# A change to a kernel

A Trainium2 kernel in raw Bass. Each change is traced through the code before it is run; then its result is given, and at the end why.

## The inputs

From the reference program:

~~~python
kernel_name = 'mk_recurrent_d1_jaxref_r8_50cd53'
~~~

The reference program's inputs, by name, type and shape:

~~~text
L0_attn_hidden_states: float32 [8, 512, 128]
L0_attn_Wq: float32 [256, 128]
L0_attn_bq: float32 [256]
L0_attn_Wk: float32 [256, 128]
L0_attn_bk: float32 [256]
L0_attn_Wv: float32 [256, 128]
L0_attn_bv: float32 [256]
L0_attn_Wo: float32 [128, 256]
L0_attn_bo: float32 [128]
L0_ffn_wq: float32 [128, 128]
L0_ffn_wk: float32 [128, 128]
L0_ffn_wv: float32 [128, 128]
L0_ffn_wp: float32 [128, 128]
L0_ffn_wo: float32 [128, 128]
L0_ffn_ln1_g: float32 [128]
L0_ffn_ln1_b: float32 [128]
L0_ffn_ln2_g: float32 [128]
L0_ffn_ln2_b: float32 [128]
L0_ffn_sel_w: float32 [128, 32]
L0_ffn_keys: float32 [32, 128, 128]
L0_ffn_values: float32 [32, 128, 128]
~~~

## The kernel

This version passes the check below. Parts that the changes do not touch are left out, as marked.

~~~python
from contextlib import ExitStack
import concourse.bass as bass
from concourse import mybir
F32 = mybir.dt.float32
FR = mybir.dt.float32r
U32 = mybir.dt.uint32
ALU = mybir.AluOpType
ACT = mybir.ActivationFunctionType
X = mybir.AxisListType.X
P = 128
B, S = 8, 512
T = S // P
H, HD = 16, 8
E, TOPK = 32, 4
NF = 59
RF = 2 * NF
RQ = RF + HD
RK = RQ + 1
QH = 4
NQ = H // QH
CE = S // P
NC = E // CE
USLOTS = 3
PSLOTS = 8
EPS = 1e-5
HEAD_SCALE = float(HD) ** -0.5
MAIN_SCALE = float(P) ** -0.5
SCORE_AT = 11
GUARD_AT = -14
TURN_AT = -20
NT = H * T
NT1 = QH * T
TICKS = SCORE_AT + NT + 10
MAIN_SCORE, MAIN_OUT = 0, 12
STATS1, MEAN1, NORM1, STATS2, MEAN2, NORM2, XN, Z, Y, VM, MG0, QK, MG1, V, MG2 = range(15)
FRONT_AT = {STATS1: 56, MEAN1: 57, NORM1: 58, STATS2: 59, MEAN2: 60, NORM2: 61, XN: 63, Z: 65, Y: 67, VM: 69}
MG3, MAIN_ROW = 1, 4
QUAD_AT = 5
PRE = 6
DENOM, INVERT = 1, (2, 3, 8, 10)
CUT = INVERT[-1] + 1
MULTIPLY, ADD = 7, 8
HCUT = ADD + 1
KEEP = 37
LAG = 3
def position_constants():
    import numpy as np
    freq = 1.0 / 10000.0 ** (np.arange(0, P, 2) / P)
    keep = 44
    n = NF - keep
    nodes2 = freq[keep] ** 2 * (1 + np.cos((2 * np.arange(n) + 1) * np.pi / (2 * n))) / 2
    nodes = np.sqrt(nodes2)
    low = freq[keep:]
    lag = np.array([[np.prod([(f * f - nodes2[m]) / (nodes2[k] - nodes2[m]) for m in range(n) if m != k])
                     for f in low] for k in range(n)])
    span = np.zeros((P, 2 * NF))
    for k in range(keep):
        span[k, k] = span[P // 2 + k, NF + k] = 1.0
    span[keep:P // 2, keep:NF] = (lag * low[None, :] / nodes[:, None]).T
    span[P // 2 + keep:, NF + keep:] = lag.T
    f = np.concatenate([freq[:keep], nodes])
    at = f[:, None] * np.arange(S)[None, :]
    sin, cos = np.sin(at), np.cos(at)
    swapped = np.concatenate([span[:, NF:], span[:, :NF]], axis=1)
    f32 = np.float32
    return {
        "c_span": np.concatenate([span, swapped], axis=1).astype(f32),
        "c_cos": np.concatenate([cos, cos]).astype(f32),
        "c_sin": np.concatenate([sin, -sin]).astype(f32),
        "c_key": np.concatenate([sin, cos]).astype(f32),
        "c_ident": np.eye(P, dtype=f32),
        "c_pick": np.concatenate([np.eye(E), np.eye(E)]).astype(f32),
        "c_iota": np.tile(np.arange(E, dtype=f32), (P, TOPK)),
    }
def build(nc, x, Wq, bq, Wk, bk, Wv, bv, Wo, bo, wq, wk, wv, wp, wo, ln1_g, ln1_b, ln2_g, ln2_b,
          sel_w, keys, values, c_span, c_cos, c_sin, c_key, c_ident, c_pick, c_iota, out):
    spill = nc.dram_tensor("spill", (4, P, S), F32, kind="Internal").ap()
    spill_w = nc.dram_tensor("spill_w", (2, P, 2 * RF), F32, kind="Internal").ap()
    low_keys = nc.dram_tensor("low_keys", (P, NC, S), F32, kind="Internal").ap()
    low_vals = nc.dram_tensor("low_vals", (P, NC, S), F32, kind="Internal").ap()
    spill_row = nc.dram_tensor("spill_row", (NQ, QH * T, P), F32, kind="Internal").ap()
    spill_main = nc.dram_tensor("spill_main", (T, P), F32, kind="Internal").ap()
    with ExitStack() as ctx:
        def sb(name, shape, dt=F32):
            return ctx.enter_context(nc.sbuf_tensor(name, shape, dt))
        def ps(name, shape, dt=F32):
            return ctx.enter_context(nc.psum_tensor(name, shape, dt))
        def sem(name):
            return ctx.enter_context(nc.semaphore(name))
        ident = sb("ident", [P, P])
        rot_a = sb("rot_a", [P, 2, S])
        rot_b = sb("rot_b", [P, 2, S])
        xres = sb("xres", [P, T, P])
        key_table = xres[0:RF, :, :].rearrange("p t d -> p (t d)")
        halves = [(rot_a, rot_b)[n // 4][:, n // 2 % 2, (n % 2) * 2 * P:(n % 2 + 1) * 2 * P] for n in range(6)]
        WqA, WkA, WvA, WoT = (v.rearrange("p (c n) -> p c n", c=2) for v in halves[0:4])
# ... lines 97 to 132 left out
        u_hi = sb("u_hi", [P, USLOTS, QH, S], FR)
        u_lo = sb("u_lo", [P, USLOTS, QH, S], FR)
        w_hi, w_lo = u_lo[:, 0, 0, 0:2 * RF], u_lo[:, 0, 1, 0:2 * RF]
        def keys_lo(e):
            return u_lo[:, 1, e // CE % QH, e % CE * P:(e % CE + 1) * P]
        def vals_lo(e):
            return u_lo[:, 2, e // CE % QH, e % CE * P:(e % CE + 1) * P]
        vals_low_stage = u_hi[:, 0:2, :, :].rearrange("p u g i -> p (u g) i")
        keys_low_stage = u_lo[:, 1:3, :, :].rearrange("p u g i -> p (u g) i")
        q_hi, q_lo, k_hi, k_lo = (prob[:, 3 + n, :].bitcast(FR) for n in range(4))
        k_hi4 = sb("k_hi4", [P, USLOTS, QH, S], FR)
# ... lines 144 to 151 left out
        rmain = sb("rmain", [P, T])
        oT = sb("oT", [P, S])
        rhead = sb("rhead", [P, T, QH])
        attn = sb("attn", [P, T, H, HD])
        attnT = oT
        src2 = sb("src2", [P, T, P])
        res = sb("res", [P, T, P])
        x2T = rot_a[:, 0, :]
        sel = sb("sel", [P, T, E])
# ... lines 161 to 163 left out
        topf = sb("topf", [P, T, 8])
        hit = attn[:, :, :, :].rearrange("p t h d -> p (t h d)").rearrange("p (t k e) -> p t k e", t=T, k=TOPK)
        gate = sb("gate", [P, T, E])
        pick32 = gate[0:2 * E, 0, :]
# ... lines 168 to 171 left out
        x2_hi, x2_lo = u_hi[:, 1, 3, :], u_hi[:, 2, 3, :]
        moeT = oT
        ps_turn = ps("ps_turn", [P, 2, S])
        ps_guard = ps("ps_guard", [P, 2, S])
# ... lines 176 to 178 left out
        names = ("w_in x_in setup_pe setup_dve w_spilled w_turned dve_order xn_ready z_ready xnT_ps zT_ps xnT_ready "
                 "xfT_ready proj_ps proj_hi proj_done y_ready qk_spilled q_turned kq0 kq1 kq2 kq3 turn_ps rot_done "
                 "u_sum u_hi_done u_lo_done guard_ps max_done maxT_ps maxT_done row_out row_in score_ps exp_done pv_done "
                 "oT_done oTT_ps attn_done mg_ps mmax_done mmaxT_ps mmaxT_done mainrow_out mainrow_in main_done attnT_ps "
                 "attnT_ready wo_ps src2_ready z2T_ps vm_done x2T_ready x2_hi_done x2_lo_done hid_hi_done hid_lo_done keys_in vals_in0 vals_in1 vals_in2 vals_in3 weights_hi weights_lo low_spilled keys_lo_in3 keys_lo_in4 keys_lo_in5 keys_lo_in6 keys_lo_in7 vals_lo_in3 vals_lo_in4 vals_lo_in5 vals_lo_in6 vals_lo_in7 logit_ps logit_ready esel_done gate_ready gateT_ps gateT_hi gateT_done "
                 "hid_ps relu_done gsel_ps hg_done moe_done moeT_ready moeTT_ps fvar_ready fvar_eps frstd_ready bvar_ready bvar_eps brstd_ready final_ready silu_in esig_done batch_done stored half_set x_free scaled multiplied inverted xn_kept memset_done").split()
        s = {n: sem(n) for n in names}
        s_vals_in = [s[f"vals_in{i}"] for i in range(NC // 2)]
        s_kq = [s[f"kq{i}"] for i in range(NQ)]
        per = dict(x_in=16, xn_ready=1, z_ready=1, xnT_ps=1, zT_ps=1, xnT_ready=1, xfT_ready=1,
                   proj_ps=6, proj_hi=2, proj_done=3, y_ready=1, qk_spilled=64, q_turned=16 * 12, kq=64,
                   turn_ps=2 * H, rot_done=2 * H, u_sum=H, u_hi_done=H, u_lo_done=H, guard_ps=NT, max_done=NT,
                   maxT_ps=NQ, maxT_done=NQ, row_in=16 * NQ, row_out=16 * NQ, mainrow_out=16, score_ps=NT + T, exp_done=NT + T, pv_done=NQ * T + T,
                   oT_done=NQ, oTT_ps=NQ, attn_done=NQ, mg_ps=T, mmax_done=T + 1, mmaxT_ps=1, mmaxT_done=1,
                   mainrow_in=16, main_done=1, attnT_ps=1, attnT_ready=1, wo_ps=1, src2_ready=1, z2T_ps=1,
                   x2T_ready=1, x2_hi_done=1, x2_lo_done=1, hid_hi_done=E, hid_lo_done=E, lo_in=16, logit_ps=1, logit_ready=1, esel_done=1, gate_ready=1, gateT_ps=1, gateT_hi=1, gateT_done=1,
                   hid_ps=E, relu_done=E, gsel_ps=E, hg_done=E, moe_done=E, moeT_ready=1, moeTT_ps=1,
                   final_ready=1, fvar_ready=2, fvar_eps=2, frstd_ready=2, bvar_ready=1, bvar_eps=1, brstd_ready=1, vm_done=2, silu_in=1, esig_done=1, batch_done=1, stored=16, x_free=1, inverted=T, scaled=1, multiplied=1, xn_kept=1)
        FLINK, NLINK = 3 + (MAIN_OUT < CUT), 18
        NW = 28 * 16
        block = ctx.enter_context(nc.Block())
        def main_slot(jb):
            return jb
        def guard_bank(n):
            return 1 if n < NT1 else n % 2
        mg_bank = (ps_guard[:, 0, :], ps_guard[:, 1, :], ps_turn[:, 1, :], ps_turn[:, 0, :])
        def bank_of(n):
            return n % 2
        def pslot(n):
            return (n + T) % PSLOTS
        @block.sync
        def _(eng):
            def load(dst, src):
                eng.dma_start(dst, src).then_inc(s["w_in"], 16)
# ... lines 213 to 243 left out
            def low_weights(b):
                for c in range(QH, NC):
                    for done, dst, src, name in (("hid_ps", 1, low_keys, "keys_lo_in"),
                                                 ("moe_done", 2, low_vals, "vals_lo_in")):
                        eng.wait_ge(s[done], b * per[done] + CE * (c - QH + 1))
                        eng.dma_start(u_lo[:, dst, c % QH, :].bitcast(F32), src[:, c, :])\
                            .then_inc(s[f"{name}{c}"], 16)
            def quad_rows(q, parts):
                for dst, part in parts:
                    src = spill[part].rearrange("(q g d) i -> q d g i", g=QH, d=HD)[q]
                    eng.dma_start(dst[RF:RQ, q % USLOTS, :, :].bitcast(F32), src).then_inc(s_kq[q], 16)
            def guard_row(b, q):
                def wait(name, k):
                    eng.wait_ge(s[name], b * per[name] + k)
                wait("maxT_done", q + 1)
                eng.dma_start(spill_row[q], rowmaxT[:, q % 2, :].bitcast(F32)).then_inc(s["row_out"], 16)
                wait("row_out", 16 * (q + 1))
                eng.dma_start(u_hi[RQ:RK, q % USLOTS, :, :].bitcast(F32),
                              spill_row[q].rearrange("(o g t) i -> o g (t i)", o=1, g=QH)).then_inc(s["row_in"], 16)
            def front(b, beside):
                def wait(name, k):
                    eng.wait_ge(s[name], b * per[name] + k)
                wait("proj_done", 2)
                for n, src in enumerate((q_hi, q_lo, k_hi, k_lo)):
                    eng.dma_start(spill[n], src.bitcast(F32)).then_inc(s["qk_spilled"], 16)
                wait("qk_spilled", 64)
                for g in range(QH):
                    for r, part in enumerate((0, 1, 0)):
                        src = spill[part].rearrange("(q g d) i -> g d q i", g=QH, d=HD)[g]
                        eng.dma_start(turn_q[32 * g + HD * r:32 * g + HD * (r + 1), :, :].bitcast(F32), src)\
                           .then_inc(s["q_turned"], 16)
                quad_rows(0, ((u_hi, 0), (u_lo, 1), (k_hi4, 2), (k_lo4, 3)))
                for q in range(1, USLOTS):
                    quad_rows(q, ((k_hi4, 2), (k_lo4, 3)))
                if beside:
                    low_weights(b - 1)
                wait("mmaxT_done", 1)
                eng.dma_start(spill_main, mainrowT[:, :].bitcast(F32)).then_inc(s["mainrow_out"], 16)
                if beside:
                    eng.wait_ge(s["moe_done"], b * per["moe_done"])
                wait("mainrow_out", 16)
                eng.dma_start(mainrow.bitcast(F32), spill_main.rearrange("(o t) i -> o (t i)", o=1))\
                    .then_inc(s["mainrow_in"], 16)
                for q in range(1, USLOTS):
                    quad_rows(q, ((u_hi, 0), (u_lo, 1)))
                guard_row(b, 0)
            def batch(b, more):
                def wait(name, k):
                    eng.wait_ge(s[name], b * per[name] + k)
                guard_row(b, 1)
                wait("score_ps", T + NT1)
                quad_rows(NQ - 1, ((u_hi, 0), (u_lo, 1), (k_hi4, 2), (k_lo4, 3)))
                guard_row(b, 2)
                if more:
                    wait("x_free", 1)
                    load_x(b + 1)
                wait("score_ps", T + 2 * NT1)
                eng.dma_start(u_lo[:, 1, :, :].bitcast(F32), low_keys[:, 0:QH, :])\
                    .then_inc(s[f"keys_lo_in{QH - 1}"], 16)
                guard_row(b, 3)
                wait("score_ps", T + 3 * NT1)
                eng.dma_start(u_lo[:, 2, :, :].bitcast(F32), low_vals[:, 0:QH, :])\
                    .then_inc(s[f"vals_lo_in{QH - 1}"], 16)
                if more:
                    front(b + 1, True)
                else:
                    low_weights(b)
                wait("batch_done", 2)
                eng.dma_start(out[b].rearrange("(t p) d -> p t d", p=P), res[:, :, :]).then_inc(s["stored"], 16)
            def load_x(b):
                eng.dma_start(xin[:, :, :], x[b].rearrange("(t p) d -> p t d", p=P)).then_inc(s["x_in"], 16)
            for c in range(0, NC, 2):
                eng.wait_ge(s["weights_lo"], c + 2)
                eng.dma_start(prob[:, c:c + 2, :].rearrange("p c (e h) -> p (c e) h", h=P),
                              values[CE * c:CE * c + 2 * CE].rearrange("e h d -> h e d"))\
                    .then_inc(s_vals_in[c // 2], 16)
            eng.dma_start(low_keys, keys_low_stage.bitcast(F32)).then_inc(s["low_spilled"], 16)
            eng.wait_ge(s["weights_lo"], 2 * NC)
            eng.dma_start(low_vals, vals_low_stage.bitcast(F32)).then_inc(s["low_spilled"], 16)
            eng.wait_ge(s["low_spilled"], 32)
            front(0, False)
            with eng.Fori(0, B - 1) as b:
                batch(b, True)
            batch(B - 1, False)
            eng.wait_ge(s["stored"], 16 * (B + 1))
        @block.tensor
        def _(eng):
            mm, tr = eng.matmul, eng.transpose
            eng.wait_ge(s["w_in"], NW)
            for c in range(2):
                tr(ps_turn[:, 0, c * P:(c + 1) * P], WoA[:, c * P:(c + 1) * P], ident[:, :])
            tail = mm(ps_turn[:, 1, 0:2 * RF], wpF, span, start=True, stop=True)
            tail.then_inc(s["setup_pe"], 1)
            eng.wait_ge(s["setup_dve"], 1)
            for c in range(2):
                mm(ps_score[:, 0, 0:P], WqA[:, c, :], WkA[:, c, :], start=c == 0, stop=c == 1)
            for c in range(2):
                mm(ps_score[:, 1, 0:P], WvA[:, c, :], WoT[:, c, :], start=c == 0, stop=c == 1)
            for c in range(2):
                mm(ps_guard[:, 0, 0:1], WkA[:, c, :], biasA[:, 0, c:c + 1], start=c == 0, stop=c == 1)
            for c in range(2):
                mm(ps_guard[:, 1, 0:1], WqA[:, c, :], biasA[:, 1, c:c + 1], start=c == 0, stop=c == 1)
            for c in range(2):
                mm(mis[:, 0:1], biasA[:, 0, c:c + 1].to_broadcast([P, P]), biasA[:, 1, c:c + 1],
                   start=c == 0, stop=c == 1)
            for c in range(2):
                tail = mm(acc[:, 0:P], biasA[:, 2, c:c + 1].to_broadcast([P, P]), WoT[:, c, :],
                          start=c == 0, stop=c == 1)
            tail.then_inc(s["setup_pe"], 1)
            eng.wait_ge(s["setup_dve"], 12)
            eng.wait_ge(s["w_turned"], 12 * 16)
            def front(b, at):
                def wait(name, k):
                    eng.wait_ge(s[name], b * per[name] + k)
                if at == XN:
                    wait("xn_ready", 1)
                    for t in range(T):
                        tail = tr(ps_turn[:, 0, t * P:(t + 1) * P], xn[:, t, :], ident[:, :])
                    tail.then_inc(s["xnT_ps"], 1)
                if at == Z:
                    wait("z_ready", 1)
                    for t in range(T):
                        tail = tr(ps_turn[:, 1, t * P:(t + 1) * P], zn[:, t, :], ident[:, :])
                    tail.then_inc(s["zT_ps"], 1)
                if at == Y:
                    wait("xnT_ready", 1)
                    mm(ps_turn[:, 0, :], wqk[:, :], xnT[:, :], start=True, stop=True).then_inc(s["proj_ps"], 1)
                    wait("xfT_ready", 1)
                    values_main(b, 0)
                if at == VM:
                    wait("y_ready", 1)
                    values_main(b, 1)
                if at == QK:
                    wait("vm_done", 2)
                    mm(ps_turn[:, 0, :], wqF[:, :], xfT[:, :], start=True, stop=True).then_inc(s["proj_ps"], 1)
                    mm(ps_turn[:, 1, :], wkF[:, :], xfT[:, :], start=True, stop=True).then_inc(s["proj_ps"], 1)
                if at == V:
                    wait("proj_done", 1)
                    for t in range(T):
                        tail = mm(ps_turn[:, 0, t * P:(t + 1) * P], xfT[:, t * P:(t + 1) * P], wvF[:, :],
                                  start=t == 0, stop=t == T - 1, skip_group_check=True)
                    tail.then_inc(s["proj_ps"], 1)
                if at == MG0:
                    main_guard(b, 0)
                if at == MG1:
                    main_guard(b, 1)
                if at == MG2:
                    wait("proj_done", 2)
                    main_guard(b, 2)
            def main_guard(b, m):
                mm(mg_bank[m], yT[:, m * P:(m + 1) * P], xnT[:, :], start=True, stop=True).then_inc(s["mg_ps"], 1)
            def values_main(b, c):
                for t in range(2 * c, 2 * c + 2):
                    tail = mm(ps_turn[:, 1 - c, (t % 2) * (P + 1):(t % 2 + 1) * (P + 1)],
                              xnT[:, t * P:(t + 1) * P], wvo[:, :], start=t % 2 == 0, stop=t % 2 == 1,
                              skip_group_check=True)
                tail.then_inc(s["proj_ps"], 1)
            def turn(b, h):
                def wait(name, k):
                    eng.wait_ge(s[name], b * per[name] + k)
# ... lines 404 to 416 left out
            def guard(b, n):
                def wait(name, k):
                    eng.wait_ge(s[name], b * per[name] + k)
                h, ib = n // T, n % T
                q, g = h // QH, h % QH
                if ib == 0:
                    wait("u_hi_done", h + 1)
                if n % NT1 == 0:
                    eng.wait_ge(s_kq[q], b * per["kq"] + 64)
                if guard_bank(n) == guard_bank(n - 1) and n >= 1:
                    wait("max_done", n)
                elif n > NT1:
                    wait("max_done", n - 1)
                mm(ps_guard[:, guard_bank(n), :], u_hi[0:RQ, q % USLOTS, g, ib * P:(ib + 1) * P],
                   k_hi4[0:RQ, q % USLOTS, g, :], start=True, stop=True).then_inc(s["guard_ps"], 1)
            def row_max(b, q):
                def wait(name, k):
                    eng.wait_ge(s[name], b * per[name] + k)
                wait("max_done", NT1 * (q + 1))
                if q == 0:
                    wait("mmaxT_done", 1)
# ... lines 438 to 444 left out
            def beside(b, e):
                def wait(name, k):
                    eng.wait_ge(s[name], b * per[name] + k)
# ... lines 448 to 454 left out
                if p >= 0 and p % 4 == 0 and p // 4 < PRE:
                    turn(b, p // 4)
                if 0 <= p - 6 < NT1:
                    guard(b, p - 6)
                if p - 6 == NT1:
                    row_max(b, 0)
            def batch(b, more):
                def wait(name, k):
                    eng.wait_ge(s[name], b * per[name] + k)
                for tick in range(TICKS):
                    if more and tick == FRONT_AT[XN]:
                        wait("rot_done", 2 * H)
                        front(b + 1, XN)
                    for at in (Z, Y, VM):
                        if more and tick == FRONT_AT[at]:
                            front(b + 1, at)
                    m = (tick - MAIN_SCORE)
                    if 0 <= m < 2 * T and m % 2 == 0:
# ... lines 473 to 478 left out
                        mm(ps_score[:, jb % 2, :], ones_row[:, :], mainrow, start=False, stop=True)\
                            .then_inc(s["score_ps"], 1)
                    if 2 <= m < 2 * T + 2 and m % 2 == 0:
                        jb = m // 2 - 1
# ... lines 483 to 494 left out
                    if 0 <= n < NT:
# ... lines 496 to 503 left out
                        mm(o, k_hi4[0:RK, slot, g, ko], u_hi[0:RK, slot, g, :], start=True, stop=False)
                        mm(o, k_hi4[0:RQ, slot, g, ko], u_lo[0:RQ, slot, g, :], start=False, stop=False)
                        mm(o, k_lo4[0:RK, slot, g, ko], u_hi[0:RK, slot, g, :], start=False, stop=True)\
                            .then_inc(s["score_ps"], 1)
                    n = tick - GUARD_AT
                    if NT1 <= n < NT:
                        guard(b, n)
                    if n % NT1 == 0 and 1 < n // NT1 <= NQ:
# ... lines 512 to 561 left out
                def hidden(e):
                    if e >= 2:
                        wait("relu_done", e - 1)
                    if e % CE == 0 and (e == 0 or e >= QH * CE):
                        eng.wait_ge(s[f"keys_lo_in{max(e // CE, QH - 1)}"], b * per["lo_in"] + 16)
                    o = ps_score[:, e % 2, :]
                    mm(o, keys_hi[:, e, :], x2_hi, start=True, stop=False)
                    mm(o, keys_lo(e), x2_hi, start=False, stop=False)
                    if e == 0:
                        wait("x2_lo_done", 1)
                    mm(o, keys_hi[:, e, :], x2_lo, start=False, stop=True).then_inc(s["hid_ps"], 1)
                def gate_row(e):
                    if e >= 1:
                        wait("hg_done", e)
                    mm(ps_guard[:, 0, :], pick[:, e:e + 1].to_broadcast([2 * E, P]), gateT[:, :],
                       start=True, stop=True).then_inc(s["gsel_ps"], 1)
# ... lines 578 to 621 left out
            with eng.Fori(0, B - 1) as b:
                batch(b, True)
            batch(B - 1, False)
        @block.vector
        def _(eng):
            def setup(ins):
                ins.then_inc(s["setup_dve"], 1)
# ... lines 629 to 653 left out
            setup(eng.tensor_copy(bqbk[:, :], mis[:, 0:1]))
            setup(eng.tensor_tensor(out_bias[:, :], acc[:, 0:P], bo_row, ALU.add))
            eng.wait_ge(s["setup_dve"], 12)
            eng.memset(carrier[:, :], 0.0).then_inc(s["batch_done"], 1)
            eng.memset(rhead[:, :, :], 0.0).then_inc(s["stored"], 16)
            eng.memset(rmain[:, :], 0.0).then_inc(s["final_ready"], 1)
            links, chain = [0], [0]
            def link(ins, fixed=False):
                links[0] += 1
                ins.then_inc(s["dve_order"], 1)
                eng.wait_ge(s["dve_order"], chain[0] + links[0])
                if fixed:
                    eng.memset(carrier[:, :], 0.0)
            def norm_stats(src):
                for t in range(T):
                    i = eng.bn_stats(stats[:, t, :], src[:, t, :])
                link(i, fixed=True)
            def norm_mean(ready):
                for t in range(T):
                    i = eng.bn_aggr(mv[:, t, :], stats[:, t, :])
                i.then_inc(s[ready], 1)
            def norm_apply(dst, src, done):
                for t in range(T):
                    i = eng.tensor_scalar(dst[:, t, :], src[:, t, :], mv[:, t, 0:1], rstd[:, t:t + 1],
                                        ALU.subtract, ALU.mult)
                i.then_inc(s[done], 1)
            def front(b, at):
                def wait(name, k):
                    eng.wait_ge(s[name], b * per[name] + k)
                if at == STATS1:
                    wait("x_in", 16)
                    norm_stats(xin)
                if at == MEAN1:
                    norm_mean("fvar_ready")
                if at == NORM1:
                    wait("frstd_ready", 1)
                    norm_apply(xn, xin, "xn_ready")
                if at == STATS2:
                    wait("xn_ready", 1)
                    eng.memset(carrier[:, :], 0.0)
                    norm_stats(xn)
                if at == MEAN2:
                    norm_mean("fvar_ready")
                if at == NORM2:
                    wait("frstd_ready", 2)
                    norm_apply(zn, xn, "z_ready")
                if at == Z:
                    wait("zT_ps", 1)
                    eng.tensor_scalar(xfT[:, :], ps_turn[:, 1, :], lnF[:, 0:1], lnF[:, 1:2], ALU.mult, ALU.add)\
                        .then_inc(s["xfT_ready"], 1)
                if at == QK:
                    for n, (lo, hi) in enumerate(((q_lo, q_hi), (k_lo, k_hi))):
                        wait("proj_hi", n + 1)
                        eng.tensor_tensor(lo, ps_turn[:, n, :], hi.bitcast(F32), ALU.subtract)\
                            .then_inc(s["proj_done"], 1)
                if at == Y:
                    values_main(b, 0)
                if at == VM:
                    values_main(b, 1)
                if at == V:
                    wait("proj_ps", 6)
                    eng.tensor_copy(vhead[:, :, 0:H * (HD + 1)].rearrange("p t (h c) -> p t h c", h=H)[:, :, :, 0:HD],
                                    ps_turn[:, 0, :].rearrange("p (t h c) -> p t h c", t=T, h=H))\
                        .then_inc(s["proj_done"], 1)
                if at in (MG0, MG1, MG2):
                    main_max(b, (MG0, MG1, MG2).index(at))
            def values_main(b, c):
                eng.wait_ge(s["proj_ps"], b * per["proj_ps"] + 2 + c)
                pv = ps_turn[:, 1 - c, 0:2 * (P + 1)].rearrange("p (t n) -> p t n", t=2)
                eng.tensor_copy(vmain[:, 2 * c:2 * c + 2, 0:P], pv[:, :, 0:P])
                eng.tensor_scalar(cmain[:, 2 * c:2 * c + 2], pv[:, :, P], bqbk[:, 0:1], None, ALU.add)\
                    .then_inc(s["vm_done"], 1)
            def main_max(b, m):
                eng.wait_ge(s["mg_ps"], b * per["mg_ps"] + m + 1)
                eng.tensor_reduce(mmax[:, 0, m:m + 1], mg_bank[m], X, ALU.max).then_inc(s["mmax_done"], 1)
            def turn(b, h, n):
                def wait(name, k):
                    eng.wait_ge(s[name], b * per[name] + k)
                if h >= 2 and n == 0:
                    wait("u_lo_done", h - 1)
                wait("turn_ps", 2 * h + n + 1)
                rot, table = ((rot_a, cosT), (rot_b, sinT))[n]
                eng.tensor_tensor(rot[0:RF, h % 2, :], ps_turn[0:RF, n, :], table[:, :], ALU.mult)\
                    .then_inc(s["rot_done"], 1)
            def guard(b, n):
                def wait(name, k):
                    eng.wait_ge(s[name], b * per[name] + k)
                q = n // NT1
                if n % NT1 == 0 and q >= 2:
                    wait("maxT_ps", q - 1)
                wait("guard_ps", n + 1)
                eng.tensor_reduce(rowmax[:, q % 2, n % NT1:n % NT1 + 1], ps_guard[:, guard_bank(n), :], X, ALU.max)\
                    .then_inc(s["max_done"], 1)
            def beside(b, e):
                def wait(name, k):
                    eng.wait_ge(s[name], b * per[name] + k)
                if e == MG3 + 1:
                    main_max(b, 3)
                    wait("mmax_done", T)
                    wait("vm_done", 2)
                    link(eng.tensor_tensor(mmax[:, 1, :], mmax[:, 0, :], cmain[:, :], ALU.add))
                    eng.tensor_tensor(mmax[:, 2, :], cmain[:, :], mmax[:, 1, :], ALU.subtract)\
                        .then_inc(s["mmax_done"], 1)
                p = e - QUAD_AT
                if p >= 0 and p % 4 < 2 and p // 4 < PRE:
                    turn(b, p // 4, p % 4)
                if 0 <= p - 6 < NT1:
                    guard(b, p - 6)
            def step(b, tick, more):
                def wait(name, k):
                    eng.wait_ge(s[name], b * per[name] + k)
                for at in (STATS1, MEAN1, NORM1, STATS2, MEAN2, NORM2, Z, Y, VM):
                    if more and tick == FRONT_AT[at] + (at > NORM2):
                        if at == NORM1:
                            wait("xn_kept", 1)
                        front(b + 1, at)
                if tick == MAIN_OUT:
                    wait("pv_done", T)
                    wait("scaled", 1)
                    for c in range(2):
                        pa = ps_acc[:, c, 0:2 * (P + 1)].rearrange("p (t n) -> p t n", t=2)
                        i = eng.reciprocal(rmain[:, 2 * c:2 * c + 2], pa[:, :, P])
                    link(i)
                    for t in range(T):
                        o = (t % 2) * (P + 1)
                        i = eng.scalar_tensor_tensor(smain[:, t, :], ps_acc[:, t // 2, o:o + P], rmain[:, t:t + 1],
                                                     out_bias[:, :], ALU.mult, ALU.add)
                    i.then_inc(s["main_done"], 1)
                n = tick - GUARD_AT
                if NT1 <= n < NT:
                    guard(b, n)
                if (tick - TURN_AT) % 4 == 0 and PRE <= (tick - TURN_AT) // 4 < H:
                    for n in range(2):
                        turn(b, (tick - TURN_AT) // 4, n)
                n = tick - SCORE_AT - 22
                if n >= 0 and n % 16 == 0 and n // 16 < NQ:
                    q = n // 16
                    wait("oTT_ps", q + 1)
                    pt = mis.rearrange("p (t g r) -> p t g r", t=T, g=QH)
                    link(eng.reciprocal(rhead[:, :, :], pt[:, :, :, HD]))
                    eng.tensor_tensor(attn[:, :, QH * q:QH * q + QH, :], pt[:, :, :, 0:HD],
                                      rhead[:, :, :].unsqueeze(3).to_broadcast([P, T, QH, HD]), ALU.mult)\
                        .then_inc(s["attn_done"], 1)
            def finish(b, tick):
                def wait(name, k):
                    eng.wait_ge(s[name], b * per[name] + k)
                tmp = attn[:, :, :, :].rearrange("p t h d -> p t (h d)")
                inverse = oT[:, :].rearrange("p (t d) -> p t d", t=T)
                if tick == DENOM:
                    wait("esig_done", 1)
                    link(eng.tensor_scalar(tmp, inverse, 1.0, None, ALU.add))
                if tick in INVERT:
                    t = INVERT.index(tick)
                    eng.reciprocal(inverse[:, t, :], tmp[:, t, :]).then_inc(s["inverted"], 1)
            def batch(b, more):
                def wait(name, k):
                    eng.wait_ge(s[name], b * per[name] + k)
                links[0], chain[0] = 0, b * NLINK + FLINK
                for tick in range(CUT, TICKS):
                    step(b, tick, more)
                wait("xn_kept", 1)
                wait("wo_ps", 1)
                link(eng.tensor_tensor(src2[:, :, :], acc.rearrange("p (t d) -> p t d", t=T), src2[:, :, :], ALU.add))
                norm_stats(src2)
                norm_mean("bvar_ready")
                wait("brstd_ready", 1)
                norm_apply(zn, src2, "src2_ready")
                wait("z2T_ps", 1)
                eng.tensor_scalar(x2T, mis, lnF[:, 2:3], lnF[:, 3:4], ALU.mult, ALU.add)\
                    .then_inc(s["x2T_ready"], 1)
                if more:
                    front(b + 1, QK)
                wait("logit_ps", 1)
                eng.tensor_scalar(selx[:, :, :], acc[:, 0:T * E].rearrange("p (t e) -> p t e", t=T), -87.0, None,
                                ALU.max).then_inc(s["logit_ready"], 1)
                if more:
                    front(b + 1, MG0)
                    front(b + 1, MG1)
                wait("esel_done", 1)
                link(eng.tensor_scalar(selx[:, :, :], sel[:, :, :], 1.0, None, ALU.add))
                link(eng.reciprocal(sel[:, :, :], selx[:, :, :]), fixed=True)
                for t in range(T):
                    i = eng.max(top[:, t, :], sel[:, t, :])
                link(i, fixed=True)
                for t in range(T):
                    i = eng.max_index(topi[:, t, :], top[:, t, :], sel[:, t, :])
                link(i)
                link(eng.tensor_copy(topf[:, :, :], topi[:, :, :]))
                for t in range(T):
                    i = eng.tensor_tensor(hit[:, t, :, :], iota[:, :, :],
                                        topf[:, t, 0:TOPK].unsqueeze(2).to_broadcast([P, TOPK, E]), ALU.is_equal)
                link(i)
                link(eng.tensor_reduce(selx[:, :, :], hit[:, :, :, :].rearrange("p t k e -> p t e k"), X, ALU.add))
                eng.tensor_tensor(gate[:, :, :], sel[:, :, :], selx[:, :, :], ALU.mult).then_inc(s["gate_ready"], 1)
                wait("gateT_hi", 1)
                eng.tensor_tensor(gateT[E:2 * E, :], mis[0:E, :], gateT[0:E, :].bitcast(F32), ALU.subtract)\
                    .then_inc(s["gateT_done"], 1)
                for e in range(E):
                    if more and e == 0:
                        front(b + 1, V)
                        front(b + 1, MG2)
                    if more:
                        beside(b + 1, e)
                    wait("relu_done", e + 1)
                    wait("gsel_ps", e + 1)
                    eng.tensor_tensor(hid[:, e % 3, :], ps_guard[:, 0, :], hid[:, e % 3, :], ALU.mult)\
                        .then_inc(s["hg_done"], 1)
                wait("moeTT_ps", 1)
                eng.tensor_tensor(src2[:, :, :], mis.rearrange("p (t d) -> p t d", t=T), src2[:, :, :], ALU.add)\
                    .then_inc(s["final_ready"], 1)
                wait("final_ready", 2)
                eng.tensor_scalar(attn[:, :, :, :].rearrange("p t h d -> p t (h d)"), src2[:, :, :], -87.0, None, ALU.max)\
                    .then_inc(s["silu_in"], 1)
                for tick in range(CUT):
                    finish(b, tick)
                    if more:
                        step(b + 1, tick, True)
                assert links[0] == NLINK or not more, links[0]
            for at in range(MG2 + 1):
                front(0, at)
# ... lines 874 to 891 left out
            with eng.Fori(0, B - 1) as b:
                batch(b, True)
            batch(B - 1, False)
        @block.scalar
        def _(eng):
            def front(b, at):
                def wait(name, k):
                    eng.wait_ge(s[name], b * per[name] + k)
                if at == XN:
                    wait("xnT_ps", 1)
                    eng.activation(xnT[:, :], ps_turn[:, 0, :], ACT.Copy).then_inc(s["xnT_ready"], 1)
                if at == Y:
                    wait("proj_ps", 1)
                    eng.activation(yT[:, :], ps_turn[:, 0, :], ACT.Identity, bias=y_bias[:, 0:1])\
                        .then_inc(s["y_ready"], 1)
                if at == QK:
                    for n, hi in enumerate((q_hi, k_hi)):
                        wait("proj_ps", n + 4)
                        eng.activation(hi, ps_turn[:, n, :], ACT.Copy).then_inc(s["proj_hi"], 1)
            def upper(b, h):
                def wait(name, k):
                    eng.wait_ge(s[name], b * per[name] + k)
                q = h // QH
                wait("u_sum", h + 1)
                if q >= USLOTS:
                    wait("score_ps", T + NT1 * (q - USLOTS + 1))
                eng.activation(u_hi[0:RF, q % USLOTS, h % QH, :], rot_a[0:RF, h % 2, :], ACT.Copy)\
                    .then_inc(s["u_hi_done"], 1)
            def row_max(b, q):
                def wait(name, k):
                    eng.wait_ge(s[name], b * per[name] + k)
                wait("maxT_ps", q + 1)
                if q >= 2:
                    wait("row_in", 16 * (q - 1))
                eng.activation(rowmaxT[:, q % 2, :], mis[0:QH * T, 0:P], ACT.Copy, scale=-1.0)\
                    .then_inc(s["maxT_done"], 1)
            def beside(b, e):
                def wait(name, k):
                    eng.wait_ge(s[name], b * per[name] + k)
                if e == MAIN_ROW:
                    wait("mmaxT_ps", 1)
                    eng.activation(mainrowT[:, :], mis[0:T, 0:P], ACT.Copy).then_inc(s["mmaxT_done"], 1)
                p = e - QUAD_AT
                if p >= 4 and p % 4 == 0 and p // 4 <= QH:
                    upper(b, p // 4 - 1)
                if p - 6 == NT1:
                    row_max(b, 0)
            def batch(b, more):
                def wait(name, k):
                    eng.wait_ge(s[name], b * per[name] + k)
                for tick in range(TICKS):
                    for at in (XN, Y):
                        if more and tick == FRONT_AT[at] + 1:
                            front(b + 1, at)
                    if tick == KEEP:
                        wait("batch_done", 1)
                        eng.activation(xres[:, :, :], xin[:, :, :], ACT.Copy).then_inc(s["x_free"], 1)
                        eng.activation(src2[:, :, :], xn[:, :, :], ACT.Copy).then_inc(s["xn_kept"], 1)
                    if tick < PRE - QH:
                        upper(b, QH + tick)
                    m = tick - MAIN_SCORE
                    if 0 <= m < 2 * T and m % 2 == 0:
                        jb = m // 2
                        wait("score_ps", jb + 1)
                        eng.activation(prob[:, main_slot(jb), :], ps_score[:, jb % 2, :], ACT.Exp, scale=MAIN_SCALE)\
                            .then_inc(s["exp_done"], 1)
                    n = tick - SCORE_AT
                    if 0 <= n < NT:
                        m = n // 4
                        wait("score_ps", T + n + 1)
                        if n % 4 == 0:
                            wait("pv_done", T if m < 2 else T + m - 1)
# ... lines 964 to 967 left out
                    n = tick - GUARD_AT
                    if n % NT1 == 0 and 1 < n // NT1 <= NQ:
                        row_max(b, n // NT1 - 1)
                    n = tick - SCORE_AT - 20
                    if n >= 0 and n % 16 == 0 and n // 16 < NQ:
                        q = n // 16
                        wait("pv_done", T + T * (q + 1))
                        if q >= 1:
                            wait("oTT_ps", q)
                        eng.activation(oT[:, :], acc, ACT.Copy).then_inc(s["oT_done"], 1)
                wait("attnT_ps", 1)
                eng.activation(attnT[:, :], mis, ACT.Copy).then_inc(s["attnT_ready"], 1)
                if more:
                    front(b + 1, QK)
                wait("x2T_ready", 1)
# ... lines 983 to 986 left out
                for e in range(E + 1):
                    if more and e < E:
                        beside(b + 1, e)
                    if e < E:
# ... lines 991 to 1005 left out
                wait("silu_in", 1)
                eng.activation(oT[:, :].rearrange("p (t d) -> p t d", t=T),
                               attn[:, :, :, :].rearrange("p t h d -> p t (h d)"), ACT.Exp, scale=-1.0)\
                    .then_inc(s["esig_done"], 1)
            eng.wait_ge(s["keys_in"], 16)
            for c in range(NC):
                eng.activation(keys_hi[:, CE * c:CE * c + CE, :].rearrange("p e h -> p (e h)"), prob[:, c, :], ACT.Copy)\
                    .then_inc(s["weights_hi"], 1)
            for c in range(NC):
                if c % 2 == 0:
                    eng.wait_ge(s_vals_in[c // 2], 16)
                eng.activation(vals_hi[:, CE * c:CE * c + CE, :].rearrange("p e h -> p (e h)"),
                               prob[:, c, :], ACT.Copy).then_inc(s["weights_hi"], 1)
            eng.wait_ge(s["weights_lo"], 2 * NC)
            for at in range(MG2 + 1):
                front(0, at)
            for e in range(E):
                if e == QUAD_AT:
                    eng.wait_ge(s["low_spilled"], 32)
                beside(0, e)
            with eng.Fori(0, B - 1) as b:
                batch(b, True)
            batch(B - 1, False)
        @block.gpsimd
        def _(eng):
            eng.memset(minus_half[:, :], -0.5).then_inc(s["half_set"], 1)
            eng.memset(eps[:, :], EPS).then_inc(s["half_set"], 1)
            eng.wait_ge(s["half_set"], 2)
            eng.memset(var_eps[:, :], 0.0).then_inc(s["scaled"], 1)
            eng.wait_ge(s["scaled"], 1)
            tmp = attn[:, :, :, :].rearrange("p t h d -> p t (h d)")
            def root(b, side, n):
                def wait(name, k):
                    eng.wait_ge(s[name], b * per[name] + k)
                wait(side + "var_ready", n)
                eng.tensor_tensor(var_eps[:, :], mv[:, :, 1], eps[:, :], ALU.add).then_inc(s[side + "var_eps"], 1)
                wait(side + "var_eps", n)
                eng.tensor_tensor(rstd[:, :], var_eps[:, :], minus_half[:, :], ALU.pow)\
                   .then_inc(s[side + "rstd_ready"], 1)
            def add(b, h):
                eng.wait_ge(s["rot_done"], b * per["rot_done"] + 2 * h + 2)
                eng.tensor_tensor(rot_a[0:RF, h % 2, :], rot_a[0:RF, h % 2, :], rot_b[0:RF, h % 2, :], ALU.add)\
                   .then_inc(s["u_sum"], 1)
            def low(b, h):
                def wait(name, k):
                    eng.wait_ge(s[name], b * per[name] + k)
                q = h // QH
                wait("u_hi_done", h + 1)
                if q >= USLOTS:
                    wait("score_ps", T + NT1 * (q - USLOTS + 1))
                eng.tensor_tensor(u_lo[0:RF, q % USLOTS, h % QH, :], rot_a[0:RF, h % 2, :],
                                  u_hi[0:RF, q % USLOTS, h % QH, :].bitcast(F32), ALU.subtract)\
                   .then_inc(s["u_lo_done"], 1)
            def beside(b, e):
                p = e - QUAD_AT
                if p >= 4 and p % 4 == 1 and p // 4 <= QH:
                    low(b, p // 4 - 1)
                if p >= 0 and p % 4 == 2 and p // 4 < PRE:
                    add(b, p // 4)
            def head(b, h):
                if PRE <= h + 1 < H:
                    add(b, h + 1)
                low(b, h)
            def batch(b, more):
                def wait(name, k):
                    eng.wait_ge(s[name], b * per[name] + k)
                for h in range(HCUT, H):
                    head(b, h)
                if more:
                    root(b + 1, "f", 1)
                    root(b + 1, "f", 2)
                root(b, "b", 1)
                wait("x2_hi_done", 1)
                eng.tensor_tensor(x2_lo, x2T, x2_hi.bitcast(F32), ALU.subtract).then_inc(s["x2_lo_done"], 1)
                for e in range(E):
                    if more:
                        beside(b + 1, e)
                    wait("hid_hi_done", e + 1)
                    if e >= 3:
                        wait("moe_done", e - 2)
                    eng.tensor_tensor(hid_lo[e % 3], hid[:, e % 3, :], hid_hi[e % 3].bitcast(F32), ALU.subtract)\
                       .then_inc(s["hid_lo_done"], 1)
                wait("silu_in", 1)
                eng.tensor_tensor(src2[:, :, :], src2[:, :, :], smain[:, :, :], ALU.mult).then_inc(s["scaled"], 1)
                for h in range(QH, HCUT):
                    if more:
                        head(b + 1, h)
                    if h == MULTIPLY:
                        wait("inverted", T)
                        wait("scaled", 2)
                        eng.tensor_tensor(tmp, src2[:, :, :], oT[:, :].rearrange("p (t d) -> p t d", t=T), ALU.mult)\
                           .then_inc(s["multiplied"], 1)
                    if h == ADD:
                        wait("multiplied", 1)
                        wait("stored", 16)
                        eng.tensor_tensor(res[:, :, :], tmp, xres[:, :, :], ALU.add).then_inc(s["batch_done"], 1)
            root(0, "f", 1)
            root(0, "f", 2)
            for e in range(E):
                beside(0, e)
            for h in range(QH, HCUT):
                head(0, h)
            with eng.Fori(0, B - 1) as b:
                batch(b, True)
            batch(B - 1, False)
_INS = ['L0_attn_hidden_states', 'L0_attn_Wq', 'L0_attn_bq', 'L0_attn_Wk', 'L0_attn_bk', 'L0_attn_Wv', 'L0_attn_bv',
        'L0_attn_Wo', 'L0_attn_bo', 'L0_ffn_wq', 'L0_ffn_wk', 'L0_ffn_wv', 'L0_ffn_wp', 'L0_ffn_wo', 'L0_ffn_ln1_g',
        'L0_ffn_ln1_b', 'L0_ffn_ln2_g', 'L0_ffn_ln2_b', 'L0_ffn_sel_w', 'L0_ffn_keys', 'L0_ffn_values']
_CONSTS = ["c_span", "c_cos", "c_sin", "c_key", "c_ident", "c_pick", "c_iota"]
def kernel(**inputs):
    import numpy as _np
    import concourse.bacc as _bacc
    from concourse import mybir as _mybir
    from concourse.bass_utils import run_bass_kernel_spmd as _run
    nc = _bacc.Bacc("TRN2", target_bir_lowering=False, num_devices=1)
    arrays, args = {}, []
    tables = position_constants()
    for name in _INS + _CONSTS:
        a = _np.ascontiguousarray(inputs[name] if name in inputs else tables[name])
        arrays[f"in_{name}_dram"] = a
        args.append(nc.dram_tensor(f"in_{name}_dram", a.shape, _mybir.dt.from_np(a.dtype), kind="ExternalInput").ap())
    args.append(nc.dram_tensor("out_0_dram", (B, S, P), F32, kind="ExternalOutput").ap())
    build(nc, *args)
    r = _run(nc, [arrays], core_ids=[0])
    return r.results[0]["out_0_dram"]
~~~

## The check

Each version is built for the chip and then run in the instruction-level simulator with its race detector on. The run must end, and the outputs must be finite and agree with the reference within bounds. A version can fail by a data race, a semaphore race, a deadlock, NaN or inf, wrong values, a read of memory that it has not written, or a refusal by the build. The simulator fills memory that was never written with NaN and refuses most reads of bytes that still belong to an earlier tile.

## Change 1, to the kernel above

~~~diff
--- before.py
+++ after.py
@@ -37,11 +37,11 @@
 MG3, MAIN_ROW = 1, 4
 QUAD_AT = 5
 PRE = 6
-DENOM, INVERT = 1, (2, 3, 8, 10)
+DENOM, INVERT = 1, (2, 15, 23, 31)
 CUT = INVERT[-1] + 1
-MULTIPLY, ADD = 7, 8
+MULTIPLY, ADD = 13, 14
 HCUT = ADD + 1
-KEEP = 37
+KEEP = 46
 LAG = 3
 def position_constants():
     import numpy as np
@@ -294,12 +294,12 @@
                 wait("score_ps", T + NT1)
                 quad_rows(NQ - 1, ((u_hi, 0), (u_lo, 1), (k_hi4, 2), (k_lo4, 3)))
                 guard_row(b, 2)
+                wait("score_ps", T + 2 * NT1)
+                eng.dma_start(u_lo[:, 1, :, :].bitcast(F32), low_keys[:, 0:QH, :])\
+                    .then_inc(s[f"keys_lo_in{QH - 1}"], 16)
                 if more:
                     wait("x_free", 1)
                     load_x(b + 1)
-                wait("score_ps", T + 2 * NT1)
-                eng.dma_start(u_lo[:, 1, :, :].bitcast(F32), low_keys[:, 0:QH, :])\
-                    .then_inc(s[f"keys_lo_in{QH - 1}"], 16)
                 guard_row(b, 3)
                 wait("score_ps", T + 3 * NT1)
                 eng.dma_start(u_lo[:, 2, :, :].bitcast(F32), low_vals[:, 0:QH, :])\
@@ -797,14 +797,14 @@
             def finish(b, tick):
                 def wait(name, k):
                     eng.wait_ge(s[name], b * per[name] + k)
-                tmp = attn[:, :, :, :].rearrange("p t h d -> p t (h d)")
-                inverse = oT[:, :].rearrange("p (t d) -> p t d", t=T)
                 if tick == DENOM:
                     wait("esig_done", 1)
-                    link(eng.tensor_scalar(tmp, inverse, 1.0, None, ALU.add))
+                    wait("stored", 16)
+                    link(eng.tensor_scalar(res[:, :, :], oT[:, :].rearrange("p (t d) -> p t d", t=T), 1.0, None,
+                                           ALU.add))
                 if tick in INVERT:
                     t = INVERT.index(tick)
-                    eng.reciprocal(inverse[:, t, :], tmp[:, t, :]).then_inc(s["inverted"], 1)
+                    eng.reciprocal(res[:, t, :], res[:, t, :]).then_inc(s["inverted"], 1)
             def batch(b, more):
                 def wait(name, k):
                     eng.wait_ge(s[name], b * per[name] + k)
@@ -1033,7 +1033,6 @@
             eng.wait_ge(s["half_set"], 2)
             eng.memset(var_eps[:, :], 0.0).then_inc(s["scaled"], 1)
             eng.wait_ge(s["scaled"], 1)
-            tmp = attn[:, :, :, :].rearrange("p t h d -> p t (h d)")
             def root(b, side, n):
                 def wait(name, k):
                     eng.wait_ge(s[name], b * per[name] + k)
@@ -1093,12 +1092,11 @@
                     if h == MULTIPLY:
                         wait("inverted", T)
                         wait("scaled", 2)
-                        eng.tensor_tensor(tmp, src2[:, :, :], oT[:, :].rearrange("p (t d) -> p t d", t=T), ALU.mult)\
+                        eng.tensor_tensor(res[:, :, :], src2[:, :, :], res[:, :, :], ALU.mult)\
                            .then_inc(s["multiplied"], 1)
                     if h == ADD:
                         wait("multiplied", 1)
-                        wait("stored", 16)
-                        eng.tensor_tensor(res[:, :, :], tmp, xres[:, :, :], ALU.add).then_inc(s["batch_done"], 1)
+                        eng.tensor_tensor(res[:, :, :], res[:, :, :], xres[:, :, :], ALU.add).then_inc(s["batch_done"], 1)
             root(0, "f", 1)
             root(0, "f", 2)
             for e in range(E):
~~~

### Trace

**Step 1. The hunks.**
- Constants: INVERT (2,3,8,10) becomes (2,15,23,31), so CUT goes 11 → 32. MULTIPLY/ADD go 7/8 → 13/14, so HCUT goes 9 → 15. KEEP goes 37 → 46. FLINK also changes through `MAIN_OUT < CUT`.
- Sync `batch`: the low-key load into `u_lo[:, 1]` moves ahead of `wait("x_free", 1)` and `load_x`.
- Vector `finish`: DENOM and the reciprocals write `res` instead of `attn` and `oT`; a `stored` wait is added before DENOM.
- GpSimd: the `tmp` alias is removed; multiply and add work in `res`; the `stored` wait is removed before the add.

**Step 2. Link counts.** Does the `dve_order` accounting survive? Links per batch are: STATS1 and STATS2 (2), MAIN_OUT (1), attention at ticks 33, 49, 65, 81 (4), the tail from `src2` to the `selx` reduce (9), `beside` (1) and DENOM (1). That makes 18, equal to NLINK. MAIN_OUT at tick 12 now falls in `range(CUT)`, inside `step(b + 1, tick, True)`, so the batch still has 18. The prologue gains one link, and `FLINK = 3 + (MAIN_OUT < CUT)` becomes 4. The prologue lines 874 to 891 are left out, so its call of `step` is not visible. The assert on `links[0]` holds.

**Step 3. `res` as workspace.** Could DENOM overwrite `res` while the previous store reads it? Batch b waits `stored` ≥ 16b + 16. The setup memset supplied 16, so this value needs the store of batch b-1. The store is a DMA counted by its full 16, which the Trainium skill's DMA page says is when everything has landed. The removed GpSimd wait is therefore covered: multiply waits `inverted`, which comes from Vector instructions behind DENOM's wait. The reciprocals read DENOM's output after `link` waits for it. In-place reciprocal and multiply use identical patterns, fp32 in SBUF, and the shapes all agree at [P, T, P]. The add waits `multiplied`.

**Step 4. `oT` and `attn`.** Scalar rewrites `oT` at tick 31 for the next batch. DENOM's read completes at its `link`; later Vector turns raise `rot_done`, GpSimd `add` waits on that and raises `u_sum`, and Scalar `upper` waits on `u_sum`. That chain orders the rewrite. `attn` is last read by the Exp that raises `esig_done`, and Vector waits for that before its attention write at tick 33.

**Step 5. The moved key load.** It waits `score_ps` T + 32, so the scores of q = 0 and 1 are done and slot 1 of `u_lo` is free; q = 3 uses slot 0. The original wait travelled with it. Putting it ahead of `x_free` removes a delay, nothing more.

**Step 6. KEEP.** At tick 46 Scalar waits `batch_done` ≥ b + 1. The setup memset gives 1, so for b = 1 this needs batch 0's add. That add also protects the reads of `xres` and `src2`. It must therefore be reachable while batch 1 is under way, which leads to the next question.

**Step 7. When can batch 0's add now run?** In GpSimd `batch(0)` the loop is `for h in range(QH, HCUT)`, now 4 to 14, with `head(b + 1, h)` executed before the multiply and add. At h = 4, `head(1, 4)` meets `PRE <= 5` as false and only calls `low(1, 4)`. At h = 8 it calls `add(1, 9)`. At h = 13 it calls `add(1, 14)`, which waits `rot_done` ≥ 32 + 30 = 62. At h = 14, `add(1, 15)` waits for 64. Only after that comes the add that increments `batch_done` to 2.

Vector issues `turn(1, h)` where `(tick - TURN_AT) // 4` equals h, so at tick 4h - 20: h = 9 at 16, h = 14 at 36, h = 15 at 40. Under the old constants the add needed only turn 9, at tick 16. Now the multiply sits behind turn 14 and the add behind turn 15.

**Step 8. What must Vector pass before tick 36?** In `step`, `n = tick - GUARD_AT` is tick + 14, and `if NT1 <= n < NT: guard(b, n)`. With NT1 = 16 and NT = 64, tick 2 gives n = 16, tick 18 gives n = 32 and tick 34 gives n = 48. So `guard(1, 48)` precedes turns 14 and 15 in Vector's program order. It executes `wait("guard_ps", n + 1)`, which is 64 + 49.

On the tensor engine `guard(1, 48)` has q = 12 // 4 = 3, and 48 % 16 == 0, so it executes `eng.wait_ge(s_kq[q], b * per["kq"] + 64)`: `kq3` ≥ 128.

**Step 9. Who raises `kq3` to 128?** `quad_rows(3, ...)` issues four DMAs of 16 each, 64 per batch. `front` calls `quad_rows` only for 0, 1 and 2; index `NQ - 1` = 3 is called only in sync `batch(b)`, after `guard_row(b, 1)` and `score_ps` T + 16. Batch 0 supplies 64, and the other 64 must come from sync `batch(1)`.

Before `batch(1)` can begin, sync must finish `batch(0)`, which ends:
`wait("batch_done", 2)` and the store to `out[b]`. For b = 0 that is `batch_done` ≥ 2: the setup's 1 plus the add of batch 0. `wait_ge` holds sync's stream there.

**Step 10. Closing the cycle.** Sync waits for `batch_done` = 2. GpSimd has yet to reach the add, waiting in `add(1, 14)` for `rot_done` of turn 14. Vector is stopped at or before tick 34, on `guard(1, 48)`. The tensor engine cannot issue that guard until `kq3` = 128. That value needs sync to enter `batch(1)`. All five waits are printed, and no other printed increment of `kq3`, `batch_done` or `rot_done` can satisfy them.

Could tensor run turn 14 early? Its `turn` is partly left out, but that does not matter: Vector's own order puts `guard(1, 48)` at tick 34 before `turn(1, 14, 0)` at tick 36. The row of q = 1 is also supplied by `guard_row(1, 1)` behind the same sync wait; the tensor-side score wait is left out, so nothing rests on it.

With the old constants the add needed turn 9 at Vector tick 16. The guards before it reach n = 29 at tick 15, still q = 1, whose `kq1` rows come from `front(1, True)` ahead of the sync wait. The circle did not exist there.

**Step 11. Remaining places.** The prologue calls `head(0, h)` up to 14 without an add, so it meets no such circle: sync is already free to enter `batch(0)`. The last batch has `more` false, skips the next batch's heads and steps, and would finish freely.

**Step 12. Weighing.** The buffer change closes in steps 3 to 5. The schedule change does not: the delayed add is needed by the end of sync's `batch(0)`, while the delay makes it depend on work that sync performs only in `batch(1)`. This holds on every schedule and is met during batch 1's early ticks, with no earlier race or build fault seen. The forecast is a deadlock.

Verdict before the run: it deadlocks (chance of passing: 3 in 100).

### Result

The version deadlocked.

~~~text
DeadlockException: Deadlock detected!
simulate(): machine quiescent with 7 timeline(s) still parked — deadlock:
  Core 0: PE waits for SP, SP waits for PL, PL waits for DVE, DVE waits for PE.
  The program has branches, so an instruction said to be still to come may never run.
  Core 0: PE is stuck at I-809 (RegisterAlu, just before kernel.py:504): row_in (Sem133) is 80 and must be >= 96. SP I-164 (DMACopy, kernel.py:261) adds 16 on each pass of its loop, and SP is stuck in that loop at I-6037; 6 more instructions would add to it.
  Core 0: SP is stuck at I-6037 (FusedRegOps, just before kernel.py:312): batch_done (Sem199) is 1 and must be >= 2. PL I-5900 (TensorTensor, kernel.py:1099) would add 1, but comes 21 instructions after I-5854, where PL is stuck; 1 more instruction would add to it.
  Core 0: PL is stuck at I-5854 (TensorTensor, kernel.py:1046): rot_done (Sem124) is 56 and must be >= 58. DVE I-3258 (TensorTensor, kernel.py:736) adds 1 on each pass of its loop, and DVE is stuck in that loop at I-4039; 37 more instructions would add to it.
  Core 0: DVE is stuck at I-4039 (TensorReduce, kernel.py:745): guard_ps (Sem128) is 105 and must be >= 106. PE I-493 (Matmult, kernel.py:430) adds 1 on each pass of its loop, and PE is stuck in that loop at I-809; 111 more instructions would add to it.
  Core 0: ACT is stuck at I-4486 (RegisterAlu, just before kernel.py:964): score_ps (Sem134) is 88 and must be >= 89. PE I-470 (Matmult, kernel.py:479) adds 1 on each pass of its loop, and PE is stuck in that loop at I-809; 135 more instructions would add to it.
~~~

## Trying a fix

Step 10 found this circle. PE's `row_in` 80 of 96 is its `guard_row(1, 1)`; DVE awaits `guard_ps` 106, PL `rot_done` 58, SP `batch_done` 2. Reciprocals reach tick 31, past PE's tick 27, and the add needs Vector's tick 40, past `guard(1, 48)` at tick 34, so SP must supply batch 1's row 1 and `kq3` before that wait.

~~~diff
--- before.py
+++ after.py
@@ -288,11 +288,11 @@
                     quad_rows(q, ((u_hi, 0), (u_lo, 1)))
                 guard_row(b, 0)
-            def batch(b, more):
-                def wait(name, k):
-                    eng.wait_ge(s[name], b * per[name] + k)
                 guard_row(b, 1)
                 wait("score_ps", T + NT1)
                 quad_rows(NQ - 1, ((u_hi, 0), (u_lo, 1), (k_hi4, 2), (k_lo4, 3)))
                 guard_row(b, 2)
+            def batch(b, more):
+                def wait(name, k):
+                    eng.wait_ge(s[name], b * per[name] + k)
                 wait("score_ps", T + 2 * NT1)
                 eng.dma_start(u_lo[:, 1, :, :].bitcast(F32), low_keys[:, 0:QH, :])\
~~~

Rows 1 and 2 and quad 3 now precede the old batch's `batch_done` wait. Row 2 needs guards up to tick 33 and Scalar's tick 34, before KEEP at 46; the add needs Vector's tick 40. Transfer counts and `score_ps` guards stay. The risk is the left-out `upper` calls: the add needs `upper` of head 14, likely before tick 46. A race hidden behind the deadlock could also show. A pass is likely. Chance of passing: 85 in 100.

The patched version passed the check.

The run confirms that the moved rows and quad break the circle; it did not run on a chip. It is a cure: their SP issue no longer follows `batch_done`. Each non-final batch's store now follows the next batch's `guard_row` 2 in SP's order. Of the moved transfers, the add needs by the printed lines only row 1 and those that raise `kq3`; whether row 2 had to move was not tested alone. "Likely before tick 46" guessed at left-out lines.

## Why change 1 failed

The code decides it, with the message for PE's left-out `row_in` wait: each wait in the circle needs an increment that stands behind another wait, so a chip would hang too (not run); the Trainium skill's page on debugging hangs names unsatisfiable waits as a cause. Before the change the add needed Vector only as far as tick 16, ahead of PE's first score of q = 1 at tick 27.

The trace in hindsight. The forecast of a deadlock was right, with the right cause: steps 7 to 10 decided it, though at a later edge than the first met.

Step 10 false: "waiting in `add(1, 14)`" and "on `guard(1, 48)`"; 58 is 32 + 2·12 + 2, so GpSimd was in `add(1, 12)`, with Vector at guard 41 and PE on `row_in`. The `kq3` edge of steps 8 and 9 is real by the code but was not reached. Step 10 also false: "The guards before it reach n = 29 at tick 15"; at tick 16 `guard` precedes `turn`, so n = 30, still q = 1. Its "All five waits are printed" is a miscount: it lists four, `batch_done`, `rot_done`, `guard_ps` and `kq3`.

Step 10 set aside the row of q = 1 because its PE wait is left out; the result settles that it stops first. Step 4 rests partly on left-out Scalar `upper` calls. The patched version's pass showed no second fault behind the deadlock.

To carry over. When a change delays the work that raises a semaphore at the end of an iteration, list what that work now waits for in the next iteration, directly or through other engines, and check that none of it is issued by a queue behind the same end-of-iteration wait.
